# A change to a kernel

A Trainium2 kernel in raw Bass. Each change is traced through the code before it is run; then its result is given, and at the end why.

## The inputs

From the reference program:

~~~python
kernel_name = 'mk_adaln_ffn_d2_seqx_r8_7d9d22'
~~~

The reference program's inputs, by name, type and shape:

~~~text
x: float32 [64, 32, 512]
itok_B_0_7: int32 [64]
itok_B_2182_4065: int32 [64]
itok_B_6_15: int32 [64]
_lenS: int32 [64]
L0_cond_W_sess: float32 [8, 32, 64]
L0_cond_b_sess: float32 [8, 64]
L0_cond_W2: float32 [64, 32]
L0_cond_b2: float32 [32]
L0_ffn_qweight: int32 [64, 512]
L0_ffn_qzeros: int32 [4, 64]
L0_ffn_scales: float16 [4, 512]
L0_ffn_bias: float16 [512]
L1_cond_base_weight: float32 [512, 512]
L1_cond_base_bias: float32 [512]
L1_cond_lora_A_w: float32 [32, 16, 512]
L1_cond_lora_B_w: float32 [32, 512, 16]
L1_ffn_W: float32 [512, 512]
L1_ffn_b: float32 [512]
L1_ffn_A: float32 [512, 32]
L1_ffn_Bmat: float32 [32, 512]
L1_ffn_LiMEs: float32 [8, 32]
~~~

## The kernel

This version passes the check below. Parts that the changes do not touch are left out, as marked.

~~~python
from contextlib import ExitStack
import concourse.bass as bass
from concourse import mybir
F32 = mybir.dt.float32
F32R = mybir.dt.float32r
F16 = mybir.dt.float16
I32 = mybir.dt.int32
ALU = mybir.AluOpType
ACT = mybir.ActivationFunctionType
AX = mybir.AxisListType
P = 128
def adaln_ffn_program(nc, x, sess_ids, seq_lens, lora_ids, chan_counts, W_sess, b_sess, W2, b2,
                      qweight, qzeros, scales, bias16_in, Wb, bb, lora_A, lora_B, W, b, A, Bmat, LiMEs, out):
    NB, C, D = x.shape
    NT = NB * C // P
    BT = P // C
    NS, _, HID = W_sess.shape
    NA, RK, _ = lora_A.shape
    KC = D // P
    R32, NE = A.shape[1], LiMEs.shape[0]
    RH = BT * RK
    NZ = 2 * NE + R32
    ZW = 64
    AZW = RH + ZW
    NX = 2 * KC + 1
    EPS, WEPS = 1e-6, 1e-9
    DEPTH = 3
    x_rows = x.rearrange("b c t -> (b c) t")
    out_rows = out.rearrange("b c t -> (b c) t")
    L_hi_dram = nc.dram_tensor("L_hi_dram", [NA * RK, D], F32).ap()
    L_lo_dram = nc.dram_tensor("L_lo_dram", [NA * RK, D], F32).ap()
    L_z_dram = nc.dram_tensor("L_z_dram", [NA * RK, 2 * ZW], F32).ap()
    with ExitStack() as ctx:
        def sb(name, shape, dt):
            return ctx.enter_context(nc.sbuf_tensor(name, shape, dt))
        def sem(name):
            return ctx.enter_context(nc.semaphore(name))
        x_all = sb("x_all", [P, NT, D], F32)
        xT_all = sb("xT_all", [P, NT, NX, P], F32R)
        ATG = sb("ATG", [P, 2, KC, D], F32R)
        WT = sb("WT", [P, 2, KC, D], F32R)
        Wbs = sb("Wbs", [P, 2, KC, D], F32R)
        xT = sb("xT", [P, 2, NX, P], F32R)
        az = sb("az", [P, 2 * KC * 2 * AZW], F32R)
        gel = sb("gel", [P, 2, D], F32)
# ... lines 46 to 49 left out
        f16 = sb("f16", [P, D], F16)
        mask16 = sb("mask16", [P, D], F16)
        iota16 = sb("iota16", [P, D], F16)
        bias16 = sb("bias16", [P, D], F16)
        wsel = sb("wsel", [P, 2, HID], F32)
        wbd = sb("wbd", [P, 2, BT, HID], F32)
        lz = sb("lz", [P, 2, 2 * ZW], F32R)
        cz = sb("cz", [P, NZ], F32)
        zall = sb("zall", [P, NT, NZ], F32)
        Bstk = sb("Bstk", [P, D], F32R)
        Rz = sb("Rz", [P, 2, KC, ZW], F32R)
        ident = sb("ident", [P, P], F32)
        ident16 = sb("ident16", [P, P], F16)
        ids_i = sb("ids_i", [P, 4, NB], I32)
# ... lines 64 to 66 left out
        hmask = sb("hmask", [P, BT, RK], F32)
# ... lines 68 to 76 left out
        bsess = sb("bsess", [P, NT * 2], F32)
# ... lines 78 to 83 left out
        hmf = sb("hmf", [P, RH], F32)
        hs = sb("hs", [P, 2, P], F32)
# ... lines 86 to 101 left out
        azv = az[:, :].rearrange("p (b k s w) -> p b k s w", b=2, k=KC, s=2)
# ... lines 103 to 106 left out
        BD = gel[:, 0, :]
        zw = gel[:, 1, :].rearrange("p (t r) -> p t r", t=NT)
        rt = x1s[:, :, :].rearrange("p a (b n) -> p (a b) n", n=NT * NE)
        lrow = sb("lrow", [P, R32], F32)
        rowsel = sb("rowsel", [P, 2], F32)
        zlo = sb("zlo", [P, AZW], F32)
        zsum = sb("zsum", [P, RH], F32)
        bm_raw = x1s[:, 0, :]
        f32r_row = x1s[:, 1, :].bitcast(F32R)
        onehot, b_raw = hs[0:NS, 0, 0:NB], hs[0:NS, 1, 0:HID]
        li_raw = hmf[0:NE, 0:R32]
        qz_i = x1s[:, 1, 0:D // 8].bitcast(I32)
        fAT = x1s[0:R32, 1, :].rearrange("r (j p) -> r j p", j=KC)
        ps = [ctx.enter_context(nc.psum_tensor(f"ps{i}", [P, D], F32)) for i in range(7)]
        ps_ct = ctx.enter_context(nc.psum_tensor("ps_ct", [P, 2 * D], F16))
        ps_hid, ps_c, ps_f, ps_x, ps_z = ps[0:2], ps[2], ps[3], ps[4], ps[5]
        ps_s = ps[6]
        z_banks = ps_x, ps_z
        def main_bank(u):
            return ps[(u + 2) % 4]
        names_dma = ["ids", "w2", "bsess_in", "W", "fA", "li", "q", "qz", "sc", "bias", "lA", "lB", "Wb", "bb",
                     "crow_in", "bz_in", "Bm", "lrow", "x0", "x1", "x2", "x3"]
        dma = {n: sem("dma_" + n) for n in names_dma}
        s_L_st = [sem("L_stored0"), sem("L_stored1")]
        s_const, s_ids, s_deq, s_setup_ps, s_setup_hi, s_setup_lo = (sem(n) for n in (
            "const_ready", "ids_ready", "dequant_done", "setup_psum", "setup_hi", "setup_lo"))
        s_lB_hi, s_lB_lo, s_Wb_hi, s_Wb_lo = (sem(n) for n in ("lB_hi", "lB_lo", "Wb_hi", "Wb_lo"))
        s_sp, s_sv = sem("small_psum"), sem("small_evac")
        s_chain = sem("dve_chain")
        s_bbB = sem("bbB_ready")
        s_bst = sem("Bmat_split")
        s_pool = sem("pool_chain")
        s_masks, s_zlo, s_zsum = sem("masks_ready"), sem("z_lo_copied"), sem("h_summed")
# ... lines 140 to 142 left out
        s_lzd = [sem("lz_in0"), sem("lz_in1")]
        s_idxw, s_idxl, s_wbd, s_az = sem("idxw_ready"), sem("idxl_ready"), sem("wbd_ready"), sem("az_ready")
        s_hid, s_gelu, s_cond, s_mask, s_c16, s_ctp, s_cT, s_ffn, s_f16, s_b16, s_x1, s_xTp, s_hi, s_lo = (
            sem(n) for n in ("hid_psum", "gelu_done", "cond_psum", "tmask", "c16_ready", "ct_psum", "cT_ready",
                             "ffn_psum", "f16_ready", "f16_biased", "x1_ready", "x1T_psum", "x1T_hi", "x1T_lo"))
        s_hz, s_hm, s_hh, s_hs, s_hTp, s_hT, s_l48, s_zh = (
            sem(n) for n in ("hz_psum", "h_masked", "h_hi", "hs_ready", "hT_psum", "hT_ready", "z_psum", "z_ready"))
        s_x1st = [sem("x1_stored0"), sem("x1_stored1")]
        s_xTst = [sem("xT_stored0"), sem("xT_stored1")]
# ... lines 152 to 158 left out
        BSESS, LIT, D2, GZ, CZ, CROW = 1, 2, 3, 4, 5, 6
        R_MAX, R_SCALE, R_LOGITS, R_DIFF, R_W, R_WT = 1, 2, 3, 4, 5, 6
        class Step:
            def __init__(self, k, c):
                self.k, self.c = k, c
            def on(self, s):
                return not isinstance(self.k, int) or 0 <= self.c - s < NT
            def tile(self, s, plus=0):
                return 2 * self.k + (self.c - s + plus)
            def half(self, s, plus=0):
                return self.k + ((self.c - s) // 2 + plus)
            def par(self, s):
                return (self.c - s) % 2
            def past(self, s, back):
                return not isinstance(self.k, int) or self.c - s - back >= 0
        FIRST = DEPTH + 2
        LAST = NT - 1
        def run_phase_a(eng, body):
            for n in range(FIRST):
                body(Step(0, n))
            with eng.Fori(0, (LAST - FIRST) // 2) as k:
                body(Step(k, FIRST))
                body(Step(k, FIRST + 1))
            for n in range(LAST, NT + DEPTH):
                body(Step(0, n))
        def row(v):
            return v.rearrange("(a n) -> a n", a=1)
        @block.sync
        def _(sp):
            for i, ids in enumerate((sess_ids, seq_lens, lora_ids, chan_counts)):
                sp.dma_start(ids_i[:, i, :], row(ids).to_broadcast([P, NB])).then_inc(dma["ids"], 16)
            sp.dma_start(W_raw, W.rearrange("(m p) o -> p m o", p=P)).then_inc(dma["W"], 16)
            sp.dma_start(lA_raw, lora_A.rearrange("a r d -> (a r) d").rearrange("(m p) d -> p m d", p=P)).then_inc(dma["lA"], 16)
# ... lines 192 to 212 left out
            def stores(n):
                if n.on(2):
                    sp.wait_ge(s_x1, n.tile(2, 1))
                    sp.dma_start(x_all[:, n.tile(2), :], x1s[:, n.par(2), :]).then_inc(s_x1st[n.par(2)], 16)
                if n.on(3):
                    sp.wait_ge(s_hT, n.tile(3, 1))
                    sp.dma_start(xT_all[:, n.tile(3), :, :].bitcast(F32), xT[:, n.par(3), :, :].bitcast(F32)).then_inc(s_xTst[n.par(3)], 16)
            run_phase_a(sp, stores)
            with sp.Fori(0, NT) as t:
                sp.wait_ge(s_out_r, t + 1)
                sp.dma_start(out_rows[bass.ts(t, P), :], x_all[:, t, :]).then_inc(s_out, 16)
            sp.wait_ge(s_out, 16 * NT)
        @block.gpsimd
        def _(pool):
            count = [0]
            def link(ins):
                count[0] += 1
                ins.then_inc(s_pool, 1)
                pool.wait_ge(s_pool, count[0])
            def band(ap, pattern, width, mult=1, base=0):
                link(nc.gpsimd.affine_select(out=ap, in_=ap, compare_op=ALU.is_ge, fill=0.0, base=base,
                                             pattern=pattern, channel_multiplier=mult))
                link(nc.gpsimd.affine_select(out=ap, in_=ap, compare_op=ALU.is_ge, fill=0.0, base=width - 1 - base,
                                             pattern=[[-s, c] for s, c in pattern], channel_multiplier=-mult))
# ... lines 237 to 255 left out
            def pool_lo(dst, src, hi, got, done):
                pool.wait_ge(*got)
                nc.gpsimd.tensor_tensor(dst, src, hi.bitcast(F32), ALU.subtract).then_inc(done, 1)
            for j in range(KC):
                pool_lo(Wbs[:, 1, j, :], Wb_raw[:, j, :], Wbs[:, 0, j, :], (s_Wb_hi, j + 1), s_Wb_lo)
# ... lines 261 to 263 left out
            def gather_w(n, s):
                t, par = n.tile(s), n.par(s)
                if n.past(s, 2):
                    pool.wait_ge(s_wg[par], 16 * n.half(s))
                    pool.wait_ge(s_wbd, n.tile(s, -1))
                nc.gpsimd.tensor_copy(idxw[:, par:par + 1], idx_w[:, bass.ds(t, 1)]).then_inc(s_idxw, 1)
                pool.wait_ge(s_idxw, n.tile(s, 1))
                pool.sem_inc(s_gate, 1)
                nc.gpsimd.indirect_dma_start(
                    wsel[:, par, :], None, W_sess.rearrange("s c h -> (s c) h"),
                    bass.IndirectOffsetOnAxis(idxw[:, par:par + 1], 0)).then_inc(s_wg[par], 16)
            def make_wbd(n, s):
                t, par = n.tile(s), n.par(s)
                pool.wait_ge(s_wg[par], 16 * n.half(s, 1))
                if n.past(s, 2):
                    pool.wait_ge(s_hid, 2 * n.tile(s, -1))
                nc.gpsimd.tensor_tensor(
                    wbd[:, par, :, :], wsel[:, par, :].unsqueeze(1).to_broadcast([P, BT, HID]),
                    mch[:, t, :].unsqueeze(2).to_broadcast([P, BT, HID]), ALU.mult).then_inc(s_wbd, 1)
            def gather_a(n, s):
                t, par = n.tile(s), n.par(s)
                if n.past(s, 2):
                    pool.wait_ge(s_hz, n.tile(s, -1))
                for j in range(BT):
                    a = pool.value_load(ids_i[0:1, 2, bass.ds(4 * t + j, 1)], min_val=0, max_val=NA - 1)
                    last = nc.gpsimd.tensor_copy(
                        azv[:, par, :, :, RK * j:RK * j + RK],
                        ATG[:, :, :, bass.ds(a * RK, RK)].rearrange("p s k w -> p k s w"))
                    if j < BT - 1:
                        last.then_inc(s_pool, 1)
                last.then_inc(s_az, 1)
            def gather_lz(n, s):
                t, par = n.tile(s), n.par(s)
                if n.past(s, 2):
                    pool.wait_ge(s_lzd[par], 16 * n.half(s))
                    pool.wait_ge(s_l48, n.tile(s, -1))
                nc.gpsimd.tensor_copy(idxl[:, par:par + 1], idx_l[:, bass.ds(t, 1)]).then_inc(s_idxl, 1)
                pool.wait_ge(s_idxl, n.tile(s, 1))
                pool.sem_inc(s_gate, 1)
                nc.gpsimd.indirect_dma_start(
                    lz[:, par, :].bitcast(F32), None, L_z_dram,
                    bass.IndirectOffsetOnAxis(idxl[:, par:par + 1], 0)).then_inc(s_lzd[par], 16)
            pool.wait_ge(s_ids, 1)
            gather_w(Step(0, 0), 0)
            make_wbd(Step(0, 0), 0)
            def gathers(n):
                if n.on(-1):
                    gather_w(n, -1)
                if isinstance(n.k, int) and n.c == 2:
                    pool.wait_ge(s_setup_lo, 2 * KC)
                    pool.wait_ge(s_sv, GZ)
                    for m in range(2):
                        pool.wait_ge(s_L_st[m], 16 * 3 * 2)
                if n.on(2):
                    gather_lz(n, 2)
                    gather_a(n, 2)
                if n.on(-1):
                    make_wbd(n, -1)
            run_phase_a(pool, gathers)
            for par in range(2):
                pool.wait_ge(s_lzd[par], 16 * NT // 2)
            pool.wait_ge(s_hz, NT)
            def gather_L(t, u, reader=None):
                if reader is not None:
                    pool.wait_ge(s_main, reader)
                nc.gpsimd.tensor_copy(idxl[:, u:u + 1], idx_l[:, bass.ds(t, 1)]).then_inc(s_li, 1)
                pool.wait_ge(s_li, t + 1)
                pool.sem_inc(s_gate, 1)
                nc.gpsimd.indirect_dma_start(L_rows[u][:, 0, :].bitcast(F32), None, L_hi_dram,
                                             bass.IndirectOffsetOnAxis(idxl[:, u:u + 1], 0)).then_inc(s_lhd[u], 16)
                nc.gpsimd.indirect_dma_start(L_rows[u][0:RH, 1, :].bitcast(F32), None, L_lo_dram,
                                             bass.IndirectOffsetOnAxis(idxl[0:RH, u:u + 1], 0)).then_inc(s_lld[u], 16)
            gather_L(0, 0)
            gather_L(1, 1)
            pool.wait_ge(s_Gp, KC)
            nc.gpsimd.memset(zp[:, :, 3, 2:R32], 0.0).then_inc(s_zones, 1)
            nc.gpsimd.memset(zp[:, :, 3, 0:2], 1.0).then_inc(s_zones, 1)
            gather_L(2, 2)
            gather_L(3, 3)
# ... lines 343 to 346 left out
        def _(act):
            def copy(dst, src):
                return nc.scalar.activation(dst, src, ACT.Copy)
            act.dma_start(fA[:, :, :], A.rearrange("(p j) r -> p j r", j=KC)).then_inc(dma["fA"], 16)
# ... lines 351 to 363 left out
            act.dma_start(b2col[:, :],
                          b2.rearrange("(n a) -> n a", a=1).unsqueeze(0).to_broadcast([BT, C, 1])).then_inc(dma["w2"], 16)
            act.dma_start(bias16[:, :], row(bias16_in).to_broadcast([P, D])).then_inc(dma["bias"], 16)
            act.dma_start(bm_raw, Bmat.unsqueeze(0).to_broadcast([BT, R32, D])).then_inc(dma["Bm"], 16)
            act.dma_start(bz[:, :], row(b)[:, 0:NE].to_broadcast([P, NE])).then_inc(dma["bz_in"], 16)
            act.dma_start(lrow[:, :], LiMEs.unsqueeze(0).to_broadcast([P // NE, NE, R32])).then_inc(dma["lrow"], 16)
            def setup_hi(k, dst, src):
                act.wait_ge(s_setup_ps, k + 1)
                copy(dst, src).then_inc(s_setup_hi, 1)
            for j in range(KC):
                setup_hi(j, WT[:, 0, j, :], ps[j % 4][:, :])
            act.wait_ge(dma["lB"], 16)
            for j in range(KC):
                copy(lBs[:, 0, j, :].rearrange("p (a r) -> p a r", r=RK), lB_raw[:, :, j, :]).then_inc(s_lB_hi, 1)
            for j in range(KC):
                setup_hi(KC + j, ATG[:, 0, j, :], ps[j % 4][:, :])
            act.wait_ge(dma["Wb"], 16)
            for j in range(KC):
                copy(Wbs[:, 0, j, :], Wb_raw[:, j, :]).then_inc(s_Wb_hi, 1)
            for m in range(KC):
                if m >= 2:
                    act.wait_ge(s_L_st[m % 2], 48)
                act.wait_ge(s_setup_ps, 2 * KC + m + 1)
                copy(L_st[:, m % 2, 0:D], ps[m % 4][:, :]).then_inc(s_setup_hi, 1)
            def stages(n):
                if n.on(2):
                    act.wait_ge(s_ffn, n.tile(2, 1))
                    if n.past(2, 1):
                        act.wait_ge(s_x1, n.tile(2))
                    copy(f16[:, :], ps_f[:, :]).then_inc(s_f16, 1)
                if n.on(3):
                    act.wait_ge(s_hz, n.tile(3, 1))
                    if n.past(3, 1):
                        act.wait_ge(s_zh, n.tile(3))
                    copy(zlo[:, :], ps_z[:, AZW:2 * AZW]).then_inc(s_zlo, 1)
                    act.wait_ge(s_hTp, n.tile(3, 1))
                    copy(xT[:, n.par(3), NX - 1, :], ps_x[:, 0:P]).then_inc(s_hT, 1)
                for p in range(2):
                    if n.on(0):
                        act.wait_ge(s_hid, 2 * n.tile(0) + p + 1)
                        if isinstance(n.k, int) and n.c == 0 and p == 0:
                            act.wait_ge(s_bst, 1)
                            act.wait_ge(s_sv, BSESS)
                        if n.past(0, 1):
                            act.wait_ge(s_cond, n.tile(0))
                        nc.scalar.activation(gel[:, p, :], ps_hid[p][:, :], ACT.Gelu,
                                             bias=bsess[:, bass.ds(2 * n.tile(0) + p, 1)]).then_inc(s_gelu, 1)
                    if p == 0 and n.on(2):
                        act.wait_ge(s_xTp, n.tile(2, 1))
                        if isinstance(n.k, int) and n.c == 2:
                            for m in range(2):
                                act.wait_ge(s_L_st[m], 48 * KC // 2)
                        if n.past(2, 2):
                            act.wait_ge(s_xTst[n.par(2)], 16 * n.half(2))
                            act.wait_ge(s_l48, n.tile(2, -1))
                        copy(xT[:, n.par(2), 0:KC, :].rearrange("p k c -> p (k c)"), ps_x[:, :]).then_inc(s_hi, 1)
            run_phase_a(act, stages)
            act.wait_ge(s_rv, R_LOGITS)
            nc.scalar.activation(rt[:, 1, :], rt[:, 0, :], ACT.Exp).then_inc(s_ra, 1)
            for k in range(2):
                act.wait_ge(s_Gp, k + 1)
                if k == 0:
                    act.wait_ge(s_az, NT)
                copy(ATG[:, 0, k, :], ps[k % 2][:, :]).then_inc(s_Ghi, 1)
            act.wait_ge(s_rv, R_DIFF)
            nc.scalar.activation(rt[:, 3, :], rt[:, 4, :], ACT.Exp, scale=-2.0).then_inc(s_ra, 1)
            for k in range(2, KC):
                act.wait_ge(s_Gp, k + 1)
                copy(ATG[:, 0, k, :], ps[k % 2][:, :]).then_inc(s_Ghi, 1)
            for q in range(4):
                act.wait_ge(s_zTp, q + 1)
                copy(zT[:, 4 * q:4 * q + 4, :].rearrange("p t c -> p (t c)"), z_banks[q % 2][:, :]).then_inc(s_zTs, 1)
            act.wait_ge(s_zTs, 4)
            def fetch(t, u, reader=None):
                if reader is not None:
                    act.wait_ge(s_main, reader)
                copy(xT[:, u % 2, :, :], xT_all[:, bass.ds(t, 1), :, :].rearrange("p t k c -> p (t k) c").bitcast(F32)).then_inc(s_xc, 1)
                copy(zTu[:, u % 2, :], zT[:, t, :].bitcast(F32)).then_inc(s_zc, 1)
            fetch(4, 0)
            fetch(5, 1)
# ... lines 444 to 449 left out
        def _(dve):
            count = [0]
            def link(ins):
                count[0] += 1
                ins.then_inc(s_chain, 1)
                dve.wait_ge(s_chain, count[0])
            def tt(o, a, bb_, op):
                return nc.vector.tensor_tensor(o, a, bb_, op)
            def ts_(o, a, s1, s2, op0, op1=None):
                return nc.vector.tensor_scalar(o, a, s1, s2, op0, op1) if op1 is not None else \
                    nc.vector.tensor_scalar(o, a, s1, None, op0)
            def stt(o, a, s, c, op0, op1):
                return nc.vector.scalar_tensor_tensor(out=o, in0=a, scalar=s, in1=c, op0=op0, op1=op1)
            def lo_of(dst, src, hi):
                return tt(dst, src, hi.bitcast(F32), ALU.subtract)
            dve.wait_ge(s_masks, 1)
            nc.vector.tensor_copy(ident16[:, :], ident[:, :]).then_inc(s_const, 1)
            link(ts_(pid_i[:, 1:2], pid_i[:, 0:1], C - 1, None, ALU.bitwise_and))
            link(ts_(pid_i[:, 2:3], pid_i[:, 0:1], RK - 1, None, ALU.bitwise_and))
# ... lines 469 to 487 left out
            def setup_lo(k, dst, src, hi, eng_sem=s_setup_lo):
                dve.wait_ge(s_setup_hi, k + 1)
                lo_of(dst, src, hi).then_inc(eng_sem, 1)
# ... lines 491 to 504 left out
            link(nc.vector.tensor_copy(liT[:, :], ps_z[0:R32, 0:NE]))
            nc.vector.tensor_copy(fAT[:, :, :].rearrange("r j p -> r (j p)"), ps_s[0:R32, :]).then_inc(s_sv, 1)
            for s in range(2):
                nc.vector.tensor_copy(Rz[:, s, :, 0:NE], WT[:, s, :, 0:NE].bitcast(F32))
# ... lines 509 to 513 left out
            link(nc.vector.tensor_copy(Rz[:, 0, :, NE:2 * NE], d2))
            lo_of(Rz[:, 1, :, NE:2 * NE], d2, Rz[:, 0, :, NE:2 * NE]).then_inc(s_sv, 1)
            dve.wait_ge(dma["bb"], 16)
            bbw = bb_raw[:, :].unsqueeze(2).to_broadcast([P, KC, P])
            link(nc.vector.tensor_copy(bbB[:, 0, :, :], bbw))
            tt(bbB[:, 1, :, :], bbw, bbB[:, 0, :, :].bitcast(F32), ALU.subtract).then_inc(s_bbB, 1)
            dve.wait_ge(s_sp, GZ)
            gz = ps_s[:, 0:KC * ZW].rearrange("p (k w) -> p k w", w=ZW)
            for par in range(2):
# ... lines 523 to 526 left out
                else:
                    g.then_inc(s_sv, 1)
            dve.wait_ge(s_sv, GZ)
            dve.wait_ge(s_lzp, 1)
            for m in range(KC):
# ... lines 532 to 536 left out
                lo_of(L_st[:, m % 2, 2 * D + ZW:2 * D + 2 * ZW], lzp,
                      L_st[:, m % 2, 2 * D:2 * D + ZW]).then_inc(s_setup_lo, 1)
                if m == 0:
                    dve.wait_ge(dma["sc"], 32)
# ... lines 541 to 553 left out
            link(nc.vector.tensor_copy(cz[:, :], ps_s[:, 0:NZ]))
            tt(cz[:, 0:NE], cz[:, 0:NE], bz[:, :], ALU.add).then_inc(s_sv, 1)
            dve.wait_ge(s_sp, CROW)
            dve.wait_ge(dma["crow_in"], 16)
            tt(crow, crow, ps_f[:, :], ALU.add).then_inc(s_sv, 1)
            dve.wait_ge(s_sv, CROW)
            last = slice(3 * R32, P)
            link(nc.vector.tensor_copy(f32r_row[last, :], crow[last, :]))
            link(lo_of(crow[last, :], crow[last, :], f32r_row[last, :]))
            link(ts_(crow[last, :], crow[last, :], rowsel[last, 1:2], None, ALU.mult))
            stt(Bstk[last, :], f32r_row[last, :].bitcast(F32), rowsel[last, 0:1], crow[last, :],
                ALU.mult, ALU.add).then_inc(s_bst, 1)
            dve.wait_ge(dma["w2"], 16 * 3)
            dve.wait_ge(dma["bias"], 16)
            def stages(n):
                if n.on(3):
                    t = n.tile(3)
                    dve.wait_ge(s_zlo, n.tile(3, 1))
                    tt(zsum[:, :], ps_z[:, 0:RH], zlo[:, 0:RH], ALU.add).then_inc(s_zsum, 1)
                    dve.wait_ge(s_zsum, n.tile(3, 1))
                    tt(hmf[:, :], zsum[:, :], hmask[:, :, :].rearrange("p j r -> p (j r)"), ALU.mult).then_inc(s_hm, 1)
                    dve.wait_ge(s_hm, n.tile(3, 1))
                    if n.past(3, 1):
                        dve.wait_ge(s_hTp, t)
                    nc.vector.tensor_copy(hs[:, 0, 0:RH].bitcast(F32R), hmf[:, :]).then_inc(s_hh, 1)
                    dve.wait_ge(s_hh, n.tile(3, 1))
                    tt(hs[:, 0, RH:2 * RH], hmf[:, :], hs[:, 0, 0:RH], ALU.subtract).then_inc(s_hs, 1)
                if n.on(2):
                    t, par = n.tile(2), n.par(2)
                    dve.wait_ge(s_f16, n.tile(2, 1))
                    tt(f16[:, :], f16[:, :], bias16[:, :], ALU.add).then_inc(s_b16, 1)
                    dve.wait_ge(s_b16, n.tile(2, 1))
                    if n.past(2, 2):
                        dve.wait_ge(s_x1st[par], 16 * n.half(2))
                        dve.wait_ge(s_xTp, n.tile(2, -1))
                    tt(x1s[:, par, :], x_all[:, t, :], f16[:, :], ALU.add).then_inc(s_x1, 1)
                if n.on(1):
                    t = n.tile(1)
                    dve.wait_ge(s_mask, n.tile(1, 1))
                    dve.wait_ge(s_cond, n.tile(1, 1))
                    if n.past(1, 1):
                        dve.wait_ge(s_ctp, t)
                    stt(c16[:, :].rearrange("p (e w) -> p w e", e=8), ps_c[:, :].rearrange("p (w e) -> p w e", e=8),
                        b2col[:, :], mask16[:, :].rearrange("p (w e) -> p w e", e=8), ALU.add, ALU.mult).then_inc(s_c16, 1)
                    dve.wait_ge(s_ctp, n.tile(1, 1))
                    if n.past(1, 1):
                        dve.wait_ge(s_ffn, t)
                    nc.vector.tensor_copy(cT16[:, :], ps_ct[:, 0:D]).then_inc(s_cT, 1)
                if n.on(0):
                    if n.past(0, 1):
                        dve.wait_ge(s_c16, n.tile(0))
                    ts_(mask16[:, :], iota16[:, :], sel[:, 1, bass.ds(n.tile(0), 1)], None, ALU.is_lt).then_inc(s_mask, 1)
                if n.on(2):
                    par = n.par(2)
                    dve.wait_ge(s_hi, n.tile(2, 1))
                    lo_of(xT[:, par, KC:2 * KC, :].rearrange("p k c -> p (k c)"), ps_x[:, :],
                          xT[:, par, 0:KC, :].rearrange("p k c -> p (k c)")).then_inc(s_lo, 1)
                if n.on(3):
                    dve.wait_ge(s_l48, n.tile(3, 1))
                    tt(zall[:, n.tile(3), :], ps_z[:, RH:RH + NZ], zlo[:, RH:RH + NZ], ALU.add).then_inc(s_zh, 1)
            run_phase_a(dve, stages)
            dve.wait_ge(s_zh, NT)
            link(tt(zall[:, :, :], zall[:, :, :], cz[:, :].unsqueeze(1).to_broadcast([P, NT, NZ]), ALU.add))
            for par in range(2):
                dve.wait_ge(s_x1st[par], 16 * NT // 2)
            steps = [0]
            def signal(ins):
                steps[0] += 1
                ins.then_inc(s_rv, 1)
                dve.wait_ge(s_rv, steps[0])
            ne3 = [P, NT, NE]
            def v(i):
                return rt[:, i, :].rearrange("p (t e) -> p t e", e=NE)
            def col(i):
                return rt[:, 7, i * NT:(i + 1) * NT]
            def bc(ap):
                return ap.unsqueeze(2).to_broadcast(ne3)
# ... lines 631 to 658 left out
            for k in range(2):
                dve.wait_ge(s_Ghi, k + 1)
                lo_of(ATG[:, 1, k, :], ps[k % 2][:, :], ATG[:, 0, k, :]).then_inc(s_Glo, 1)
            dve.wait_ge(dma["lrow"], 16)
            link(tt(BD.rearrange("p (t r) -> p t r", t=NT), blk[:, :, 0:1].to_broadcast([P, NT, R32]),
# ... lines 664 to 672 left out
            for k in range(2, KC):
                dve.wait_ge(s_Ghi, k + 1)
                lo_of(ATG[:, 1, k, :], ps[k % 2][:, :], ATG[:, 0, k, :]).then_inc(s_Glo, 1)
            dve.wait_ge(s_rp, 3)
            signal(nc.vector.tensor_copy(rt[:, 5, :].rearrange("p (n a) -> p n a", a=2),
# ... lines 678 to 687 left out
            def finish(t, u):
                dve.wait_ge(s_main, t + 1)
                tt(x_all[:, t, :], x_all[:, t, :], main_bank(u)[:, :], ALU.add).then_inc(s_out_r, 1)
# ... lines 691 to 694 left out
        def _(pe):
            mm = nc.tensor.matmul
            def split_product(dst, lhs, rhs, start=True, stop=True):
                n = 0
                for j in range(KC):
                    for a, c in ((0, 0), (0, 1), (1, 0)):
                        last = mm(dst, lhs(a, j), rhs(c, j), start=start and n == 0, stop=stop and n == 3 * KC - 1)
                        n += 1
                return last
# ... lines 704 to 723 left out
            pe.wait_ge(dma["fA"], 16)
            pe.wait_ge(s_sv, BSESS)
            nc.tensor.transpose(ps_z[0:R32, 0:NE], li_raw[:, :], ident[0:NE, 0:NE])
            for j in range(KC):
                last = nc.tensor.transpose(ps_s[0:R32, j * P:(j + 1) * P], fA[:, j, :], ident[:, :])
            last.then_inc(s_sp, 1)
            pe.wait_ge(s_sv, LIT)
            for j in range(KC):
                last = mm(ps_s[:, j * NE:(j + 1) * NE], fAT[:, j, :], liT[:, :], start=j == 0, stop=j == KC - 1,
                          skip_group_check=True)
            last.then_inc(s_sp, 1)
            pe.wait_ge(s_sv, D2)
            pe.wait_ge(s_Wb_lo, KC)
            for k in range(KC):
# ... lines 738 to 745 left out
            for m in range(KC):
                pe.wait_ge(s_setup_lo, KC + m + 1)
                rows = slice(m * P, (m + 1) * P)
                last = split_product(ps[m % 4][:, :], lambda a, j: lBs[:, a, j, rows], lambda a, j: WT[:, a, j, :])
                last.then_inc(s_setup_ps, 1)
            pe.wait_ge(s_bbB, 1)
            pe.wait_ge(s_sv, GZ)
            last = split_product(ps_s[:, 0:ZW], lambda a, j: bbB[:, a, j, :], lambda a, j: Rz[:, a, j, :])
            last.then_inc(s_sp, 1)
            pe.wait_ge(s_setup_lo, 3 * KC)
            last = split_product(ps_f[:, :], lambda a, j: bbB[:, a, j, :], lambda a, j: WT[:, a, j, :])
            last.then_inc(s_sp, 1)
            pe.wait_ge(s_sv, CROW)
            pe.wait_ge(dma["w2"], 16 * 3)
            pe.wait_ge(dma["x0"], 16)
            pe.wait_ge(s_deq, 1)
            def hidden(n, p):
                t = n.tile(0)
                if p == 0:
                    pe.wait_ge(s_wbd, n.tile(0, 1))
                if n.past(0, 1):
                    pe.wait_ge(s_gelu, 2 * t + (p - 1))
                mm(ps_hid[p][:, :], wbd[:, n.par(0), 2 * p:2 * p + 2, :].rearrange("p a h -> p (a h)"),
                   x_all[:, t, :], start=True, stop=True).then_inc(s_hid, 1)
            def stages(n):
                if isinstance(n.k, int) and n.c == 3:
                    for g in ("x1", "x2", "x3"):
                        pe.wait_ge(dma[g], 16)
                if n.on(3):
                    t, par = n.tile(3), n.par(3)
                    pe.wait_ge(s_lo, n.tile(3, 1))
                    pe.wait_ge(s_az, n.tile(3, 1))
                    if n.past(3, 1):
                        pe.wait_ge(s_zh, t)
                    for k in range(KC):
                        if k == KC - 1:
                            for kk in range(KC):
                                mm(ps_z[:, 0:AZW], xT[:, par, KC + kk, :], azv[:, par, kk, 0, :],
                                   start=False, stop=False, skip_group_check=True)
                        last = mm(ps_z[:, 0:2 * AZW], xT[:, par, k, :], azv[:, par, k, :, :].rearrange("p s w -> p (s w)"),
                                  start=k == 0, stop=k == KC - 1, skip_group_check=True)
                    last.then_inc(s_hz, 1)
                if n.on(1):
                    t = n.tile(1)
                    pe.wait_ge(s_gelu, 2 * t + 2)
                    if n.past(1, 1):
                        pe.wait_ge(s_c16, t)
                    for p in range(2):
                        last = mm(ps_c[2 * C * p:2 * C * p + 2 * C, :], W2bd[:, :, :].rearrange("p a s -> p (a s)"),
                                  gel[:, p, :], start=True, stop=True)
                    last.then_inc(s_cond, 1)
                if n.on(3):
                    pe.wait_ge(s_hs, n.tile(3, 1))
                    nc.tensor.transpose(ps_x[:, 0:P], hs[:, 0, :], ident[:, :]).then_inc(s_hTp, 1)
                if n.on(0):
                    hidden(n, 0)
                if n.on(2):
                    t, par = n.tile(2), n.par(2)
                    pe.wait_ge(s_x1, n.tile(2, 1))
                    if n.past(2, 1):
                        pe.wait_ge(s_hT, t)
                    for k in range(KC):
                        last = nc.tensor.transpose(ps_x[:, k * P:(k + 1) * P], x1s[:, par, k * P:(k + 1) * P], ident[:, :])
                    last.then_inc(s_xTp, 1)
                if n.on(1):
                    t = n.tile(1)
                    pe.wait_ge(s_c16, n.tile(1, 1))
                    if n.past(1, 1):
                        pe.wait_ge(s_cT, t)
                    for c in range(KC):
                        last = nc.tensor.transpose(ps_ct[:, c * P:(c + 1) * P], c16[:, c * P:(c + 1) * P], ident16[:, :])
                    last.then_inc(s_ctp, 1)
                if n.on(0):
                    hidden(n, 1)
                if n.on(3):
                    par = n.par(3)
                    pe.wait_ge(s_hT, n.tile(3, 1))
                    pe.wait_ge(s_lzd[par], 16 * n.half(3, 1))
                    for c in range(2):
                        last = mm(ps_z[:, RH:AZW], xT[:, par, NX - 1, :], lz[:, par, c * ZW:(c + 1) * ZW],
                                  start=False, stop=c == 1, skip_group_check=True)
                    last.then_inc(s_l48, 1)
                if n.on(1):
                    t = n.tile(1)
                    pe.wait_ge(s_cT, n.tile(1, 1))
                    if n.past(1, 1):
                        pe.wait_ge(s_f16, t)
                    for c in range(KC):
                        last = mm(ps_f[:, :], cT16[:, c * P:(c + 1) * P], W16[:, c, :], start=c == 0, stop=c == KC - 1)
                    last.then_inc(s_ffn, 1)
            run_phase_a(pe, stages)
            def G_rows(k):
                if k >= 2:
                    pe.wait_ge(s_Glo, k - 1)
                split_product(ps[k % 2][:, :], lambda a, j: Wbs[:, a, j, k * P:(k + 1) * P],
                              lambda a, j: WT[:, a, j, :]).then_inc(s_Gp, 1)
            def main_x(u, operands, with_G=False):
                q = 0
                for j in range(KC):
                    if with_G:
                        pe.wait_ge(s_Glo, j + 1)
                    for a, c in ((0, 0), (0, 1), (1, 0)):
                        mm(main_bank(u)[:, :], operands[:, a * KC + j, :], ATG[:, c, j, :], start=q == 0, stop=False)
                        q += 1
            def main_rest(k, u, operands, zt):
                dst = main_bank(u)[:, :]
                pe.wait_ge(s_lhd[u], 16 * k + 16)
                mm(dst, operands[:, NX - 1, :], L_rows[u][:, 0, :], start=False, stop=False)
                pe.wait_ge(s_lld[u], 16 * k + 16)
                mm(dst, operands[0:RH, NX - 1, :], L_rows[u][0:RH, 1, :], start=False, stop=False)
                mm(dst, zt, Bstk[:, :], start=False, stop=True).then_inc(s_main, 1)
            G_rows(0)
            pe.wait_ge(s_rv, R_MAX)
            mm(ps_s[0:2, 0:P], small[:, 0:2], ident[:, :], start=True, stop=True).then_inc(s_rp, 1)
            pe.wait_ge(s_rv, R_SCALE)
            mm(ps_s[:, 0:2], ones2[:, :], small[0:2, 6:8], start=True, stop=True).then_inc(s_rp, 1)
            for k in range(1, KC):
                G_rows(k)
            for par in range(2):
                pe.wait_ge(s_xTst[par], 16 * NT // 2)
            main_x(0, xT_all[:, 0], with_G=True)
            pe.wait_ge(s_rv, R_W)
            nc.tensor.transpose(ps_s[:, 0:P], rt[:, 2, :], ident[:, :]).then_inc(s_rp, 1)
            main_x(1, xT_all[:, 1])
            pe.wait_ge(s_rv, R_WT)
            mm(ps_z[:, :], rt[:, 5, :], BD, start=True, stop=True).then_inc(s_rp, 1)
            main_x(2, xT_all[:, 2])
            main_x(3, xT_all[:, 3])
            pe.wait_ge(s_zones, 2)
            for q in range(4):
# ... lines 876 to 881 left out
                last.then_inc(s_zTp, 1)
            pe.wait_ge(s_bst, 1)
            for u in range(4):
                if u == 0:
# ... lines 886 to 894 left out
INPUTS = ['x', 'itok_B_0_7', 'itok_B_2182_4065', 'itok_B_6_15', '_lenS',
# ... lines 896 to 899 left out
def kernel(**inputs):
# ... lines 901 to 905 left out
    for name in INPUTS:
        a = np.ascontiguousarray(inputs[name])
        arrays["in_" + name] = a
        args.append(nc.dram_tensor("in_" + name, a.shape, mybir.dt.from_np(a.dtype), kind="ExternalInput").ap())
    args.append(nc.dram_tensor("out_0", inputs["x"].shape, mybir.dt.float32, kind="ExternalOutput").ap())
# ... lines 911 to 913 left out
~~~

## The check

Each version is built for the chip and then run in the instruction-level simulator with its race detector on. The run must end, and the outputs must be finite and agree with the reference within bounds. A version can fail by a data race, a semaphore race, a deadlock, NaN or inf, wrong values, a read of memory that it has not written, or a refusal by the build. The simulator fills memory that was never written with NaN and refuses most reads of bytes that still belong to an earlier tile.

## Change 1, to the kernel above

~~~diff
--- before.py
+++ after.py
@@ -110,7 +110,7 @@
         lrow = sb("lrow", [P, R32], F32)
         rowsel = sb("rowsel", [P, 2], F32)
         zlo = sb("zlo", [P, AZW], F32)
-        zsum = sb("zsum", [P, RH], F32)
+        zsum = sb("zsum", [P, AZW], F32)
         bm_raw = x1s[:, 0, :]
         f32r_row = x1s[:, 1, :].bitcast(F32R)
         onehot, b_raw = hs[0:NS, 0, 0:NB], hs[0:NS, 1, 0:HID]
@@ -280,18 +280,6 @@
                 nc.gpsimd.tensor_tensor(
                     wbd[:, par, :, :], wsel[:, par, :].unsqueeze(1).to_broadcast([P, BT, HID]),
                     mch[:, t, :].unsqueeze(2).to_broadcast([P, BT, HID]), ALU.mult).then_inc(s_wbd, 1)
-            def gather_a(n, s):
-                t, par = n.tile(s), n.par(s)
-                if n.past(s, 2):
-                    pool.wait_ge(s_hz, n.tile(s, -1))
-                for j in range(BT):
-                    a = pool.value_load(ids_i[0:1, 2, bass.ds(4 * t + j, 1)], min_val=0, max_val=NA - 1)
-                    last = nc.gpsimd.tensor_copy(
-                        azv[:, par, :, :, RK * j:RK * j + RK],
-                        ATG[:, :, :, bass.ds(a * RK, RK)].rearrange("p s k w -> p k s w"))
-                    if j < BT - 1:
-                        last.then_inc(s_pool, 1)
-                last.then_inc(s_az, 1)
             def gather_lz(n, s):
                 t, par = n.tile(s), n.par(s)
                 if n.past(s, 2):
@@ -310,13 +298,10 @@
                 if n.on(-1):
                     gather_w(n, -1)
                 if isinstance(n.k, int) and n.c == 2:
-                    pool.wait_ge(s_setup_lo, 2 * KC)
-                    pool.wait_ge(s_sv, GZ)
                     for m in range(2):
                         pool.wait_ge(s_L_st[m], 16 * 3 * 2)
                 if n.on(2):
                     gather_lz(n, 2)
-                    gather_a(n, 2)
                 if n.on(-1):
                     make_wbd(n, -1)
             run_phase_a(pool, gathers)
@@ -385,6 +370,15 @@
                     act.wait_ge(s_L_st[m % 2], 48)
                 act.wait_ge(s_setup_ps, 2 * KC + m + 1)
                 copy(L_st[:, m % 2, 0:D], ps[m % 4][:, :]).then_inc(s_setup_hi, 1)
+            def gelu(n, p):
+                act.wait_ge(s_hid, 2 * n.tile(0) + p + 1)
+                if isinstance(n.k, int) and n.c == 0 and p == 0:
+                    act.wait_ge(s_bst, 1)
+                    act.wait_ge(s_sv, BSESS)
+                if n.past(0, 1):
+                    act.wait_ge(s_cond, n.tile(0))
+                nc.scalar.activation(gel[:, p, :], ps_hid[p][:, :], ACT.Gelu,
+                                     bias=bsess[:, bass.ds(2 * n.tile(0) + p, 1)]).then_inc(s_gelu, 1)
             def stages(n):
                 if n.on(2):
                     act.wait_ge(s_ffn, n.tile(2, 1))
@@ -394,29 +388,36 @@
                 if n.on(3):
                     act.wait_ge(s_hz, n.tile(3, 1))
                     if n.past(3, 1):
-                        act.wait_ge(s_zh, n.tile(3))
+                        act.wait_ge(s_zsum, n.tile(3))
                     copy(zlo[:, :], ps_z[:, AZW:2 * AZW]).then_inc(s_zlo, 1)
+                if n.on(0):
+                    gelu(n, 0)
+                if n.on(2):
+                    act.wait_ge(s_xTp, n.tile(2, 1))
+                    if isinstance(n.k, int) and n.c == 2:
+                        for m in range(2):
+                            act.wait_ge(s_L_st[m], 48 * KC // 2)
+                    if n.past(2, 2):
+                        act.wait_ge(s_xTst[n.par(2)], 16 * n.half(2))
+                        act.wait_ge(s_l48, n.tile(2, -1))
+                    copy(xT[:, n.par(2), 0:KC, :].rearrange("p k c -> p (k c)"), ps_x[:, :]).then_inc(s_hi, 1)
+                if n.on(2):
+                    t, par = n.tile(2), n.par(2)
+                    if isinstance(n.k, int) and n.c == 2:
+                        act.wait_ge(s_setup_lo, 2 * KC)
+                        act.wait_ge(s_sv, GZ)
+                    if n.past(2, 2):
+                        act.wait_ge(s_hz, n.tile(2, -1))
+                    for j in range(BT):
+                        a = act.value_load(ids_i[0:1, 2, bass.ds(4 * t + j, 1)], min_val=0, max_val=NA - 1)
+                        last = copy(azv[:, par, :, :, RK * j:RK * j + RK],
+                                    ATG[:, :, :, bass.ds(a * RK, RK)].rearrange("p s k w -> p k s w").bitcast(F32))
+                    last.then_inc(s_az, 1)
+                if n.on(0):
+                    gelu(n, 1)
+                if n.on(3):
                     act.wait_ge(s_hTp, n.tile(3, 1))
-                    copy(xT[:, n.par(3), NX - 1, :], ps_x[:, 0:P]).then_inc(s_hT, 1)
-                for p in range(2):
-                    if n.on(0):
-                        act.wait_ge(s_hid, 2 * n.tile(0) + p + 1)
-                        if isinstance(n.k, int) and n.c == 0 and p == 0:
-                            act.wait_ge(s_bst, 1)
-                            act.wait_ge(s_sv, BSESS)
-                        if n.past(0, 1):
-                            act.wait_ge(s_cond, n.tile(0))
-                        nc.scalar.activation(gel[:, p, :], ps_hid[p][:, :], ACT.Gelu,
-                                             bias=bsess[:, bass.ds(2 * n.tile(0) + p, 1)]).then_inc(s_gelu, 1)
-                    if p == 0 and n.on(2):
-                        act.wait_ge(s_xTp, n.tile(2, 1))
-                        if isinstance(n.k, int) and n.c == 2:
-                            for m in range(2):
-                                act.wait_ge(s_L_st[m], 48 * KC // 2)
-                        if n.past(2, 2):
-                            act.wait_ge(s_xTst[n.par(2)], 16 * n.half(2))
-                            act.wait_ge(s_l48, n.tile(2, -1))
-                        copy(xT[:, n.par(2), 0:KC, :].rearrange("p k c -> p (k c)"), ps_x[:, :]).then_inc(s_hi, 1)
+                    copy(xT[:, n.par(3), NX - 1, :], ps_s[:, 0:P]).then_inc(s_hT, 1)
             run_phase_a(act, stages)
             act.wait_ge(s_rv, R_LOGITS)
             nc.scalar.activation(rt[:, 1, :], rt[:, 0, :], ACT.Exp).then_inc(s_ra, 1)
@@ -566,27 +567,24 @@
             dve.wait_ge(dma["w2"], 16 * 3)
             dve.wait_ge(dma["bias"], 16)
             def stages(n):
+                if n.on(2):
+                    dve.wait_ge(s_f16, n.tile(2, 1))
+                    tt(f16[:, :], f16[:, :], bias16[:, :], ALU.add).then_inc(s_b16, 1)
                 if n.on(3):
-                    t = n.tile(3)
+                    if n.past(3, 1):
+                        dve.wait_ge(s_zh, n.tile(3))
                     dve.wait_ge(s_zlo, n.tile(3, 1))
-                    tt(zsum[:, :], ps_z[:, 0:RH], zlo[:, 0:RH], ALU.add).then_inc(s_zsum, 1)
-                    dve.wait_ge(s_zsum, n.tile(3, 1))
-                    tt(hmf[:, :], zsum[:, :], hmask[:, :, :].rearrange("p j r -> p (j r)"), ALU.mult).then_inc(s_hm, 1)
-                    dve.wait_ge(s_hm, n.tile(3, 1))
-                    if n.past(3, 1):
-                        dve.wait_ge(s_hTp, t)
-                    nc.vector.tensor_copy(hs[:, 0, 0:RH].bitcast(F32R), hmf[:, :]).then_inc(s_hh, 1)
-                    dve.wait_ge(s_hh, n.tile(3, 1))
-                    tt(hs[:, 0, RH:2 * RH], hmf[:, :], hs[:, 0, 0:RH], ALU.subtract).then_inc(s_hs, 1)
+                    tt(zsum[:, :], ps_z[:, 0:AZW], zlo[:, :], ALU.add).then_inc(s_zsum, 1)
                 if n.on(2):
                     t, par = n.tile(2), n.par(2)
-                    dve.wait_ge(s_f16, n.tile(2, 1))
-                    tt(f16[:, :], f16[:, :], bias16[:, :], ALU.add).then_inc(s_b16, 1)
                     dve.wait_ge(s_b16, n.tile(2, 1))
                     if n.past(2, 2):
                         dve.wait_ge(s_x1st[par], 16 * n.half(2))
                         dve.wait_ge(s_xTp, n.tile(2, -1))
                     tt(x1s[:, par, :], x_all[:, t, :], f16[:, :], ALU.add).then_inc(s_x1, 1)
+                if n.on(3):
+                    dve.wait_ge(s_zsum, n.tile(3, 1))
+                    tt(hmf[:, :], zsum[:, 0:RH], hmask[:, :, :].rearrange("p j r -> p (j r)"), ALU.mult).then_inc(s_hm, 1)
                 if n.on(1):
                     t = n.tile(1)
                     dve.wait_ge(s_mask, n.tile(1, 1))
@@ -595,6 +593,15 @@
                         dve.wait_ge(s_ctp, t)
                     stt(c16[:, :].rearrange("p (e w) -> p w e", e=8), ps_c[:, :].rearrange("p (w e) -> p w e", e=8),
                         b2col[:, :], mask16[:, :].rearrange("p (w e) -> p w e", e=8), ALU.add, ALU.mult).then_inc(s_c16, 1)
+                if n.on(3):
+                    dve.wait_ge(s_hm, n.tile(3, 1))
+                    if n.past(3, 1):
+                        dve.wait_ge(s_hTp, n.tile(3))
+                    nc.vector.tensor_copy(hs[:, 0, 0:RH].bitcast(F32R), hmf[:, :]).then_inc(s_hh, 1)
+                    dve.wait_ge(s_hh, n.tile(3, 1))
+                    tt(hs[:, 0, RH:2 * RH], hmf[:, :], hs[:, 0, 0:RH], ALU.subtract).then_inc(s_hs, 1)
+                if n.on(1):
+                    t = n.tile(1)
                     dve.wait_ge(s_ctp, n.tile(1, 1))
                     if n.past(1, 1):
                         dve.wait_ge(s_ffn, t)
@@ -610,7 +617,7 @@
                           xT[:, par, 0:KC, :].rearrange("p k c -> p (k c)")).then_inc(s_lo, 1)
                 if n.on(3):
                     dve.wait_ge(s_l48, n.tile(3, 1))
-                    tt(zall[:, n.tile(3), :], ps_z[:, RH:RH + NZ], zlo[:, RH:RH + NZ], ALU.add).then_inc(s_zh, 1)
+                    tt(zall[:, n.tile(3), :], zsum[:, RH:RH + NZ], ps_s[:, P:P + NZ], ALU.add).then_inc(s_zh, 1)
             run_phase_a(dve, stages)
             dve.wait_ge(s_zh, NT)
             link(tt(zall[:, :, :], zall[:, :, :], cz[:, :].unsqueeze(1).to_broadcast([P, NT, NZ]), ALU.add))
@@ -776,7 +783,7 @@
                     pe.wait_ge(s_lo, n.tile(3, 1))
                     pe.wait_ge(s_az, n.tile(3, 1))
                     if n.past(3, 1):
-                        pe.wait_ge(s_zh, t)
+                        pe.wait_ge(s_zsum, t)
                     for k in range(KC):
                         if k == KC - 1:
                             for kk in range(KC):
@@ -794,16 +801,13 @@
                         last = mm(ps_c[2 * C * p:2 * C * p + 2 * C, :], W2bd[:, :, :].rearrange("p a s -> p (a s)"),
                                   gel[:, p, :], start=True, stop=True)
                     last.then_inc(s_cond, 1)
-                if n.on(3):
-                    pe.wait_ge(s_hs, n.tile(3, 1))
-                    nc.tensor.transpose(ps_x[:, 0:P], hs[:, 0, :], ident[:, :]).then_inc(s_hTp, 1)
                 if n.on(0):
                     hidden(n, 0)
                 if n.on(2):
                     t, par = n.tile(2), n.par(2)
                     pe.wait_ge(s_x1, n.tile(2, 1))
                     if n.past(2, 1):
-                        pe.wait_ge(s_hT, t)
+                        pe.wait_ge(s_lo, t)
                     for k in range(KC):
                         last = nc.tensor.transpose(ps_x[:, k * P:(k + 1) * P], x1s[:, par, k * P:(k + 1) * P], ident[:, :])
                     last.then_inc(s_xTp, 1)
@@ -818,13 +822,10 @@
                 if n.on(0):
                     hidden(n, 1)
                 if n.on(3):
-                    par = n.par(3)
-                    pe.wait_ge(s_hT, n.tile(3, 1))
-                    pe.wait_ge(s_lzd[par], 16 * n.half(3, 1))
-                    for c in range(2):
-                        last = mm(ps_z[:, RH:AZW], xT[:, par, NX - 1, :], lz[:, par, c * ZW:(c + 1) * ZW],
-                                  start=False, stop=c == 1, skip_group_check=True)
-                    last.then_inc(s_l48, 1)
+                    pe.wait_ge(s_hs, n.tile(3, 1))
+                    if n.past(3, 1):
+                        pe.wait_ge(s_zh, n.tile(3))
+                    nc.tensor.transpose(ps_s[:, 0:P], hs[:, 0, :], ident[:, :]).then_inc(s_hTp, 1)
                 if n.on(1):
                     t = n.tile(1)
                     pe.wait_ge(s_cT, n.tile(1, 1))
@@ -833,6 +834,14 @@
                     for c in range(KC):
                         last = mm(ps_f[:, :], cT16[:, c * P:(c + 1) * P], W16[:, c, :], start=c == 0, stop=c == KC - 1)
                     last.then_inc(s_ffn, 1)
+                if n.on(3):
+                    par = n.par(3)
+                    pe.wait_ge(s_hT, n.tile(3, 1))
+                    pe.wait_ge(s_lzd[par], 16 * n.half(3, 1))
+                    for c in range(2):
+                        last = mm(ps_s[:, P:P + ZW], xT[:, par, NX - 1, :], lz[:, par, c * ZW:(c + 1) * ZW],
+                                  start=c == 0, stop=c == 1, skip_group_check=True)
+                    last.then_inc(s_l48, 1)
             run_phase_a(pe, stages)
             def G_rows(k):
                 if k >= 2:
~~~

### Trace

1. Hunks in order.
- `zsum` widens from RH to AZW columns.
- Pool loses `gather_a`, its `s_hz`, `s_setup_lo` and `s_sv` waits in `gathers`, and the `s_pool` increments inside it.
- Act gains `gelu(n, p)`. The zlo guard changes from `s_zh` to `s_zsum`. The az copies arrive with `value_load`. The hT copy moves last and reads `ps_s[:, 0:P]`.
- DVE moves the f16 bias add to the front. zsum covers AZW columns, and the hmf and hs work is spread out. zall reads `zsum` and `ps_s[:, P:P+NZ]`.
- PE guards ps_z by `s_zsum` and ps_x by `s_lo`. The hs transpose and the lz product move to ps_s and later in the step.

2. Sizes. hs holds 2·RH = P columns, so RH = 64, ZW = 64 and AZW = 128. `4 * q + 4` over four q gives NT = 16. NZ ≤ ZW, so RH+NZ ≤ 128 stays inside `zsum`. The growth is 256 bytes per partition; the full SBUF total cannot be formed because declarations are left out.

3. Is zall still the same sum? Before, it was ps_z[RH:] with the lz product accumulated, plus zlo[RH:]. Now `zsum` takes `ps_z[:, 0:AZW]` plus all of `zlo`, and the lz product arrives separately in `ps_s[:, P:P + ZW]`. The two add to the same terms. The add has one SBUF and one PSUM input, which VectorE allows.

4. Does the ps_s group start cleanly? The lz product has `start=c == 0`. The Trainium skill's PSUM page says such a matmul clears bits, not data, over the bank, then overwrites; c = 1 then adds. Columns 0:P hold the transpose, already copied because PE waits `s_hT` first. Nothing accumulates there, so the cleared bits do no harm.

5. Can two engines meet in bank ps_s? For tile t: PE transpose → `s_hTp` → Act copy → `s_hT` → PE product → `s_l48` → DVE zall → `s_zh`. The next transpose waits `s_zh` ≥ t+1. For t = 0, PE has waited `s_sv` CROW = 6, after DVE's cz read at 5. After the loop PE writes ps_s only behind `s_rv` R_MAX, and DVE reaches that after `dve.wait_ge(s_zh, NT)`. Every pair is ordered.

6. Is ps_z reused too early? PE tile t waits `s_zsum` ≥ t, so tile t-1's zsum has read columns 0:AZW. That zsum had waited `s_zlo`, so Act's read of AZW:2·AZW is finished as well. Only zsum now reads zlo, so Act's guard `s_zsum` ≥ t suffices. zsum itself is overwritten only after `dve.wait_ge(s_zh, n.tile(3))`, which covers the previous zall. hmf waits `s_zsum` for its same-engine read.

7. In the stages, ps_x now holds only the x1 transposes. PE waits `s_lo` ≥ t; lo reads ps_x after `s_hi`, hence after Act's read. Row `NX - 1` of xT at tile n-3 has an older reader and store at tile n-5. Act's hi copy at the previous step waited `s_xTst` and `s_l48` covering that tile. At step 18, on(2) is false, but step 17 waited for tile 13, the same parity as 15.

8. The SP store waits only `s_hT`; does that cover the lo half? hT follows hTp, hs, zsum, zlo and hz, and hz followed PE's wait on `s_lo`. It does.

9. The az move: which waits vanish with Pool's block? `s_setup_lo` ≥ 2·KC and `s_sv` ≥ GZ reappear on Act at c == 2. The L_st wait stands just before, in the hi copy. The overwrite guard `s_hz` ≥ tile-1 reappears under `past(2, 2)`. ATG's hi half was written by Act itself, but DVE's lo steps wait `s_setup_hi`, and Act waits their `s_setup_lo`, so that read-after-write is ordered.

10. Who fills `ids_i` before Act's `value_load`? Act has waited `s_hid`, PE's hidden waited `s_wbd`, and Pool waited `s_ids` before any of it. The increment of `s_ids` is in left-out code, but Pool relied on the same value for the same bytes.

11. Only the last of four az copies increments `s_az`. Were Pool's core-skew rules needed? The Trainium skill's TensorE page describes ScalarE as strict FIFO, so the last completion stands for the earlier ones. Step increments are still one per tile, and `act.wait_ge(s_az, NT)` remains true before ATG is overwritten. PE waits `s_az` ≥ t+1 before reading. The source has a partition dimension and three more, bitcast F32 to F32R output as in `fetch`; legal for ScalarE in SBUF.

12. Removed `s_pool` increments: `link` counts only its own, and the printed later Pool code uses other semaphores. Lines 343 to 346 are not visible.

13. Deadlock by hand, step 3 (tiles 3, 2, 1, 0 at stages 0 to 3). PE hz(0) needs lo and az of tile 0 from step 2. Act f16(1) needs ffn(1) of step 2, then zlo(0). DVE b16(1), zsum(0), x1(1), hmf(0), then c16(2) after cond(2), then hs(0). PE goes cond(2), hidden(3,0), xTp(1) after x1(1), ctp(2), hidden(3,1), hTp(0) after hs(0), ffn(2) after DVE's cT(2) and f16(1). Act gelu0, hi(1), az(1), gelu1, hT(0). PE then does l48(0). DVE does mask, lo(1) after hi(1), and zall(0) after l48(0). No wait points forward.

14. Middle step 8: added waits are `s_zsum` ≥ 5, `s_zh` ≥ 5, `s_lo` ≥ 6, all completed in step 7. Act's az(6) waits `s_hz` ≥ 5, from step 7. Pool's lz(6) waits `s_l48` ≥ 5, also step 7, while PE's step 7 needs lz(4), gathered in step 6. Steps 16 to 18 drop stages 0, 1 and 2 in turn; step 18 leaves hz(15) through zall(15), all with earlier inputs met.

15. hs is overwritten after `s_hTp` ≥ t; f16 after `s_x1`. Afterwards, main_bank(1) is ps_f, whose last Act read precedes x1(15), which PE waited for. ps_x is safe by PE's `s_lo` ≥ 16, ps_z by the chain to `s_hs`. Pool's later `s_hz` ≥ NT also covers Act's az writes, since PE waited `s_az`.

16. No fault is found. The riskiest access is the shared ps_s bank, closed by `pe.wait_ge(s_zh, n.tile(3))`; next is Act's az write, closed by `act.wait_ge(s_hz, n.tile(2, -1))`. Residual risk lies in unseen aliases and SBUF space. The forecast is a pass.

Verdict before the run: it passes the check (chance of passing: 87 in 100).

### Result

The version passed the check.

## Why change 1 passed

A near version failed with a data race:

~~~text
PsumBankConflict: PSUM bank conflict (core 0): DVE READ(ps5) and the earlier PE WRITE(ps5) both use PSUM bank 5, partitions 0-31, and nothing orders them: the earlier instruction is PE instruction #276 and engine DVE is only synchronized with PE instructions through #268.
Prior Instruction I-2500 :  PE Matmult out=[dt.float32@ps5_set+256:[[512, 128], [1, 256]]] in=[dt.float32r@az_set+1792:[[2048, 128], [1, 256]], dt.float32r@xT_set+1536:[[2304, 128], [1, 128]]] start_tensor_calc=False stop_tensor_calc=True tile_size=(128, 128) tile_position=(0, 0)  update:S[hz_psum]++1
[cut]
~~~

From that version to this one (the hunks that bear on the fault; 3 others are left out):

~~~diff
--- before.py
+++ after.py
@@ -122,5 +122,4 @@
         ps_hid, ps_c, ps_f, ps_x, ps_z = ps[0:2], ps[2], ps[3], ps[4], ps[5]
         ps_s = ps[6]
-        z_half = ps_z[:, 0:2 * AZW], ps_z[:, 2 * AZW:4 * AZW]
         z_banks = ps_x, ps_z
         def main_bank(u):
@@ -573,6 +572,8 @@
                     tt(f16[:, :], f16[:, :], bias16[:, :], ALU.add).then_inc(s_b16, 1)
                 if n.on(3):
+                    if n.past(3, 1):
+                        dve.wait_ge(s_zh, n.tile(3))
                     dve.wait_ge(s_zlo, n.tile(3, 1))
-                    tt(zsum[:, :], z_half[n.par(3)][:, 0:RH], zlo[:, 0:RH], ALU.add).then_inc(s_zsum, 1)
+                    tt(zsum[:, :], ps_z[:, 0:AZW], zlo[:, :], ALU.add).then_inc(s_zsum, 1)
                 if n.on(2):
                     t, par = n.tile(2), n.par(2)
@@ -617,5 +618,5 @@
                 if n.on(3):
                     dve.wait_ge(s_l48, n.tile(3, 1))
-                    tt(zall[:, n.tile(3), :], z_half[n.par(3)][:, RH:RH + NZ], zlo[:, RH:RH + NZ], ALU.add).then_inc(s_zh, 1)
+                    tt(zall[:, n.tile(3), :], zsum[:, RH:RH + NZ], ps_s[:, P:P + NZ], ALU.add).then_inc(s_zh, 1)
             run_phase_a(dve, stages)
             dve.wait_ge(s_zh, NT)
@@ -782,12 +783,12 @@
                     pe.wait_ge(s_lo, n.tile(3, 1))
                     pe.wait_ge(s_az, n.tile(3, 1))
-                    if n.past(3, 2):
-                        pe.wait_ge(s_zh, n.tile(3, -1))
+                    if n.past(3, 1):
+                        pe.wait_ge(s_zsum, t)
                     for k in range(KC):
                         if k == KC - 1:
                             for kk in range(KC):
-                                mm(z_half[par][:, 0:AZW], xT[:, par, KC + kk, :], azv[:, par, kk, 0, :],
+                                mm(ps_z[:, 0:AZW], xT[:, par, KC + kk, :], azv[:, par, kk, 0, :],
                                    start=False, stop=False, skip_group_check=True)
-                        last = mm(z_half[par], xT[:, par, k, :], azv[:, par, k, :, :].rearrange("p s w -> p (s w)"),
+                        last = mm(ps_z[:, 0:2 * AZW], xT[:, par, k, :], azv[:, par, k, :, :].rearrange("p s w -> p (s w)"),
                                   start=k == 0, stop=k == KC - 1, skip_group_check=True)
                     last.then_inc(s_hz, 1)
@@ -824,5 +825,5 @@
                     pe.wait_ge(s_hs, n.tile(3, 1))
                     if n.past(3, 1):
-                        pe.wait_ge(s_hT, n.tile(3))
+                        pe.wait_ge(s_zh, n.tile(3))
                     nc.tensor.transpose(ps_s[:, 0:P], hs[:, 0, :], ident[:, :]).then_inc(s_hTp, 1)
                 if n.on(1):
@@ -839,6 +840,6 @@
                     pe.wait_ge(s_lzd[par], 16 * n.half(3, 1))
                     for c in range(2):
-                        last = mm(z_half[par][:, RH:AZW], xT[:, par, NX - 1, :], lz[:, par, c * ZW:(c + 1) * ZW],
-                                  start=False, stop=c == 1, skip_group_check=True)
+                        last = mm(ps_s[:, P:P + ZW], xT[:, par, NX - 1, :], lz[:, par, c * ZW:(c + 1) * ZW],
+                                  start=c == 0, stop=c == 1, skip_group_check=True)
                     last.then_inc(s_l48, 1)
             run_phase_a(pe, stages)
~~~

The place most open to breaking is bank `ps_z` when PE starts the next tile's product. Here PE waits `pe.wait_ge(s_zsum, t)`, and DVE's only `ps_z` read in the stages is the zsum add that raises `s_zsum`. That add waited `s_zlo`, so Act's read is finished too. The late zall add reads `zsum` and `ps_s`, and `pe.wait_ge(s_zh, n.tile(3))` holds the next transpose off that bank.

The near version kept two `z_half` views in one bank and waited only under `past(3, 2)`, for `s_zh` of two tiles back. Tile 1 therefore had no such wait. The message's write starts at column 256, with az offset 1792 = 1024 + 3·256: parity 1, k = 3, the eighth and last matmul of that tile's product. DVE was synchronized through #268, and 276 − 268 = 8, so #268 is likely tile 0's last lz product. The DVE read, whose text is cut, is then likely zall of tile 0 in the other half.

The deciding rule, in the message and the Trainium skill's PSUM page alike, goes by bank and quadrant: different columns do not separate two engines. The starting kernel was protected by `pe.wait_ge(s_zh, t)`.

The trace in hindsight. Step 6 decided it: it lists every `ps_z` reader in the stages and ties both to `s_zsum`, with step 3 showing that zall left that bank. Step 5 closes the new sharing of `ps_s`. The counts hold on recounting: in step 8 of the loop, `s_zsum` and `s_zh` need 5 and `s_lo` needs 6, all reached in step 7. Step 16 ranks `ps_s` as riskiest, while the near version broke on `ps_z`; both were closed. Step 10 rests on the left-out increment of `s_ids`, step 2 leaves the SBUF total unformed, and step 12 leaves lines unseen; the pass settles these for the build and simulator. No chip run is given.

To carry over. When a wait that guards a PSUM bank is loosened or a tile is split into halves of one bank, list every later read of that bank by another engine and check that the next PE write waits for the last one, whatever columns each touches.
